# A change to a kernel

A Trainium2 kernel in raw Bass for eight cores. Each change is traced through the code before it is run; then its result is given, and at the end why.

## The inputs

From the reference program:

~~~python
kernel_name = 'mk_prb_d1_jaxref_1024_b3e958'
def setup_inputs(seed: int = 0):
    np.random.seed(seed)
    _w = jnp.asarray
    def _L0_attn_setup():
        import jax, jax.numpy as jnp
        import numpy as np
        EMBED_DIM = 1024
        NUM_HEADS = 16
        HEAD_DIM = EMBED_DIM // NUM_HEADS
        key = jax.random.key(seed)
        k1, k2, k3 = jax.random.split(key, 3)
        B, S, E = (2, 2048, EMBED_DIM)
        x = jax.random.normal(k1, (B, S, E), dtype=jnp.float32)
        w_qkv = jax.random.normal(k2, (3 * E, E), dtype=jnp.float32) * (1.0 / np.sqrt(E))
        w_out = jax.random.normal(k3, (E, E), dtype=jnp.float32) * (1.0 / np.sqrt(E))
        return {'x': x, 'w_qkv': w_qkv, 'w_out': w_out}
    _L0_attn_in = _L0_attn_setup()
    def _L0_ffn_setup():
        import jax, jax.numpy as jnp
        import numpy as np
        B, S, D, H, E, K = (4, 2048, 1024, 4096, 4, 2)
        key = jax.random.key(seed)
        ks = jax.random.split(key, 7)
        s1 = 1.0 / np.sqrt(D)
        s2 = 1.0 / np.sqrt(H)
        return {'x': jax.random.normal(ks[0], (B, S, D), jnp.float32), 'w1': jax.random.uniform(ks[1], (E, D, H), jnp.float32, -s1, s1), 'b1': jax.random.uniform(ks[2], (E, H), jnp.float32, -s1, s1), 'w2': jax.random.uniform(ks[3], (E, H, D), jnp.float32, -s2, s2), 'b2': jax.random.uniform(ks[4], (E, D), jnp.float32, -s2, s2), 'wr': jax.random.uniform(ks[5], (D, E), jnp.float32, -s1, s1), 'br': jax.random.uniform(ks[6], (E,), jnp.float32, -s1, s1)}
    _L0_ffn_in = _L0_ffn_setup()
    _d = {
        "L0_attn_x": _L0_attn_in["x"],
        "L0_attn_w_qkv": _L0_attn_in["w_qkv"],
        "L0_attn_w_out": _L0_attn_in["w_out"],
        "L0_ffn_w1": _L0_ffn_in["w1"],
        "L0_ffn_b1": _L0_ffn_in["b1"],
        "L0_ffn_w2": _L0_ffn_in["w2"],
        "L0_ffn_b2": _L0_ffn_in["b2"],
        "L0_ffn_wr": _L0_ffn_in["wr"],
        "L0_ffn_br": _L0_ffn_in["br"],
    }
    _x0 = _d["L0_attn_x"]
    _d["L0_attn_x"] = jax.random.normal(jax.random.fold_in(jax.random.key(seed), 1), (8, 2048, 1024), dtype=_x0.dtype)
    del _x0
    return _d
~~~

## The kernel

This version passes the check below. Parts that the changes do not touch are left out, as marked.

~~~python
import contextlib
import numpy as np
import concourse.bass as bass
import concourse.mybir as mybir
from concourse.bass_utils import run_bass_kernel_spmd
F32 = mybir.dt.float32
BF16 = mybir.dt.bfloat16
I32 = mybir.dt.int32
AF = mybir.ActivationFunctionType
ALU = mybir.AluOpType
AX = mybir.AxisListType
S = 2048
D = 1024
NE = 4
HID = 4096
NTS = 16
NDC = 8
NPAIR = 8
CAP = 1152
ENGINES = ("sync", "gpsimd", "tensor", "vector", "scalar")
class _Plan:
    def __init__(self):
        self.blocks = [{e: [] for e in ENGINES}]
        self.conds = {}
    def brk(self, cond=None):
        self.blocks.append({e: [] for e in ENGINES})
        if cond is not None:
            self.conds[len(self.blocks) - 1] = cond
    def emit(self, eng, fn):
        self.blocks[-1][eng].append(fn)
    def run(self, nc):
        for k, blk_ops in enumerate(self.blocks):
            if not any(blk_ops[e] for e in ENGINES):
                continue
            cond = self.conds.get(k)
            def body(e, ops):
                if cond is None:
                    for f in ops:
                        f(e)
                else:
                    with e.If(cond(e)):
                        for f in ops:
                            f(e)
            with nc.Block() as blk:
                for eng, add in (("sync", blk.sync), ("gpsimd", blk.gpsimd), ("tensor", blk.tensor),
                                 ("vector", blk.vector), ("scalar", blk.scalar)):
                    ops = blk_ops[eng]
                    if ops:
                        add(lambda e, ops=ops: body(e, ops))
def build_nc():
    nc = bass.Bass("TRN2", target_bir_lowering=False)
    x_h = nc.dram_tensor("x", [S, D], F32, kind="ExternalInput")
    wqk_h = nc.dram_tensor("wqk", [NPAIR, 128, 2048], F32, kind="ExternalInput")
    wv_h = nc.dram_tensor("wv", [2, 128, 4096], F32, kind="ExternalInput")
    wo_h = nc.dram_tensor("wo", [128, 8192], F32, kind="ExternalInput")
    w1_h = nc.dram_tensor("w1", [NE, D, HID], F32, kind="ExternalInput")
    b1_h = nc.dram_tensor("b1", [NE, HID], F32, kind="ExternalInput")
    w2_h = nc.dram_tensor("w2", [NE, HID, D], F32, kind="ExternalInput")
    b2_h = nc.dram_tensor("b2", [NE, D], F32, kind="ExternalInput")
    wr_h = nc.dram_tensor("wrt", [NE, D], F32, kind="ExternalInput")
    br_h = nc.dram_tensor("br", [NE], F32, kind="ExternalInput")
    y_h = nc.dram_tensor("y", [S, D], F32, kind="ExternalOutput")
    xn_h = nc.dram_tensor("xn_tm", [S, D], BF16, kind="Internal")
    perm_h = nc.dram_tensor("perm", [NE * S, 2], F32, kind="Internal")
    base = (nc.sbuf_base + 31) // 32 * 32
    def at(name, shape, dt, off):
        return nc.alloc_sbuf_tensor_at(name, shape, dt, offset=base + off)
    top = [0]
    def small(name, shape, dt=F32):
        size = 2 if dt == BF16 else 4
        for s in shape[1:]:
            size *= s
        t = at(name, shape, dt, top[0])
        top[0] += (size + 31) // 32 * 32
        return t
    ident = small("ident", [128, 128])
    tri = small("tri", [128, 128])
# ... lines 78 to 88 left out
    cm05 = small("cm05", [128, 1])
    br_bc = small("br_bc", [128, 4])
    bst = small("bst", [128, 48])
    mv = small("mv", [128, 32])
    std_a = small("std_a", [128, 16])
    r_a = small("r_a", [128, 16])
    nmr_a = small("nmr_a", [128, 16])
    lraw = small("lraw", [128, 128])
    lgt = small("lgt", [128, 64])
    m1a = small("m1a", [128, 16])
    b1st = at("b1st", [32, 512], F32, top[0])
    cmpa = small("cmpa", [128, 256])
    cmpb = small("cmpb", [128, 256])
    cnt = small("cnt", [128, 64])
    mask2 = small("mask2", [128, 64])
    exa = small("exa", [128, 64])
    g2a = small("g2a", [128, 64])
    Sa = small("Sa", [128, 16])
    rSa = small("rSa", [128, 16])
    agate = small("agate", [128, 64])
    coef = small("coef", [128, 128])
    tid_i = small("tid_i", [128, 16], I32)
    tid_f = small("tid_f", [128, 16])
    cumA = small("cumA", [128, 64])
    cumB = small("cumB", [128, 64])
    totf = small("totf", [128, 64])
    spf = small("spf", [128, 64])
    nef = small("nef", [128, 4])
    nmxf = small("nmxf", [128, 1])
    nmxi = small("nmxi", [128, 1], I32)
    unf = small("unf", [128, 64])
    posf = small("posf", [128, 64])
    slotf = small("slotf", [128, 64])
    slotn = small("slotn", [128, 64], I32)
    pay = small("pay", [128, 128])
    pgt = small("pgt", [128, 128])
    idx_sb = small("idx_sb", [128, 64], I32)
    gate_sb = small("gate_sb", [128, 64])
    SMALL = 14080
    assert top[0] <= SMALL, top[0]
    o_xn, o_v, o_g, o_qk = SMALL, SMALL + 32768, SMALL + 65536, SMALL + 81920
    o_p = o_qk + 16384
    o_cat = o_p + 24576
    o_wv = o_cat + 32768
    o_wp = o_wv + 16384
    o_xg = o_wp + 8192
    xn_fm = at("xn_fm", [128, NDC * S], BF16, o_xn)
    v_sb = at("v_sb", [128, NTS * NPAIR * 192], BF16, o_v)
    q_sb = [at(f"q{i}", [128, S], BF16, o_qk + 8192 * i) for i in range(2)]
    k_sb = [at(f"k{i}", [128, S], BF16, o_qk + 4096 + 8192 * i) for i in range(2)]
    p_sb = [at(f"p{i}", [128, 1024], BF16, o_p + 2048 * i) for i in range(3)]
    rcp = at("rcp", [128, 512], F32, o_p + 6144)
    coefT = at("coefT", [128, S], BF16, o_p + 20480)
    cat = at("cat", [128, NPAIR * S], BF16, o_cat)
    wv = [at(f"wv{i}", [128, 4096], BF16, o_wv + 8192 * i) for i in range(2)]
    wo = at("wo_sb", [128, 8192], BF16, o_wv)
    wp = [at(f"wp{i}", [128, 2048], BF16, o_wp + 4096 * i) for i in range(2)]
    wr_bc = at("wr_bc", [128, 4096], F32, o_xg)
    junk = at("junk", [128, 1024], BF16, o_xg + 16384)
    xt_off = [o_wv + 8192 + 4096 * t for t in range(2)] + [o_p + 4096 * t for t in range(6)] + \
        [o_cat + 4096 * t for t in range(8)]
    xt = [at(f"xt{t}", [128, 2048], F32, xt_off[t]) if t % 2 == 0 else None for t in range(NTS)]
    xr = [at(f"xr{i}", [128, 1024], F32, o) for i, o in
          enumerate((o_wp, o_wp + 4096, o_p + 16384))]
    w1b = [at(f"w1b{i}", [128, 4096], BF16, o_xn + 8192 * i) for i in range(4)]
    h_sb = at("h_sb", [128, 16 * CAP], BF16, o_v)
    gacc = at("gacc", [128, 1024], F32, o_v + 36864)
    c8 = at("c8", [8, 1024], F32, o_p + 16384)
    cst = at("cst", [128, 1024], BF16, o_wp + 6144)
    dst4 = [at(f"dst{i}", [128, 1024], F32, o_cat + 36864 + 4096 * i) for i in range(4)]
    gw = at("gw", [128, 4096], BF16, o_v + 40960)
    w2b = [at(f"w2b{i}", [128, 4096], BF16, o_qk + 8192 * i) for i in range(4)]
    yacc = at("yacc", [128, 9 * 1024], F32, o_cat)
    xg = at("xg", [128, 8 * CAP], BF16, o_xg)
    xstA = [at(f"xstA{i}", [128, 1024], BF16, o_p + 8192 + 2048 * i) for i in range(4)]
    xstB = [at(f"xstB{i}", [128, 1024], BF16, o_cat + 36864 + 2048 * i) for i in range(9)]
    assert o_xg + 18432 <= nc.sbuf_top - base, (o_xg + 18432, nc.sbuf_top - base)
    def xtile(ts):
        return xt[ts - ts % 2][:, (ts % 2) * 1024:(ts % 2 + 1) * 1024]
    P01 = nc.alloc_psum_tensor("P01", [128, 1024], F32)
    P23 = nc.alloc_psum_tensor("P23", [128, 1024], F32)
    P45 = nc.alloc_psum_tensor("P45", [128, 1024], F32)
    P67 = nc.alloc_psum_tensor("P67", [128, 1024], F32)
    SB = [P01, P23]
    FB = [P67[:, 0:512], P67[:, 512:1024]]
    ctx = contextlib.ExitStack()
    names = ["SX", "SWR", "SWO", "SXN", "SPM", "SPL", "SB2", "ST", "SV", "SS", "SG", "SXT", "SGW"]
    for pre, n in (("SXD", 8), ("SWV", 2), ("SWQ", 2), ("SXR", 3), ("SY", 3), ("SA", 2),
                   ("SGA", 9), ("SWA", 4), ("SWB", 4), ("SCD", 4)):
        names += [f"{pre}{i}" for i in range(n)]
    sem = {n: ctx.enter_context(nc.semaphore(n)) for n in names}
    C = {n: 0 for n in sem}
    P = _Plan()
    def W(eng, s, v):
        if v > 0:
            P.emit(eng, lambda e, s=s, v=v: e.wait_ge(sem[s], v))
    def I(eng, s, fn, n=1):
        if n >= 16 and C[s] > 0:
            W(eng, s, C[s])
        C[s] += n
        v = C[s]
        P.emit(eng, lambda e, fn=fn, s=s, n=n: fn(e).then_inc(sem[s], n))
        return v
    def E(eng, fn):
        P.emit(eng, fn)
    def VD(fn):
        E("vector", fn)
        E("vector", lambda v: v.drain())
    for j in range(8):
        I("sync", f"SXD{j}", lambda e, j=j: e.dma_start(
            xt[2 * j][:].rearrange("p (t d) -> p t d", d=1024),
            x_h.ap()[j * 256:(j + 1) * 256, :].rearrange("(t p) d -> p t d", p=128)), 16)
        if j == 0:
            v_b1 = I("sync", "SX", lambda e: e.dma_start(
                b1st[:].rearrange("r (k c) -> r k c", k=4),
                b1_h.ap().rearrange("k (r c) -> r k c", r=32)), 16)
            v_wr = I("sync", "SX", lambda e: e.dma_start(
                wr_bc[0:1, :], wr_h.ap().rearrange("(a k) d -> a (k d)", a=1)), 16)
            v_br = I("sync", "SWR", lambda e: e.dma_start(
                br_bc[:], bass.AP(br_h, 0, [[0, 128], [1, 4]])), 16)
    v_wq = {}
    def load_wqk(hp):
        v_wq[hp] = I("gpsimd", f"SWQ{hp % 2}", lambda g: g.dma_start(wp[hp % 2][:], wqk_h.ap()[hp]), 16)
    def load_wv(i):
        I("gpsimd", f"SWV{i}", lambda g: g.dma_start(wv[i][:], wv_h.ap()[i]), 16)
    def _consts1(g):
        g.memset(ident[:], 1.0)
# ... lines 216 to 221 left out
        g.memset(c0125[:], 0.125)
        g.drain()
        g.affine_select(out=ident[:], in_=ident[:], compare_op=ALU.is_equal,
                        fill=0.0, base=0, pattern=[[-1, 128]], channel_multiplier=1)
        return g.affine_select(out=identb[:], in_=identb[:], compare_op=ALU.is_equal,
                               fill=0.0, base=0, pattern=[[-1, 128]], channel_multiplier=1)
    def _consts2(g):
        g.memset(tri[:], 1.0)
        g.memset(tri_bf[:], 1.0)
        g.memset(bass.AP(v_sb, 64, [[NTS * NPAIR * 192, 128], [192, NTS * NPAIR], [1, 64]]), 1.0)
        g.memset(sel[:], 0.0)
        g.memset(lowt[:], 1.0)
        g.memset(lraw[:], 0.0)
        g.iota(tid_i[:], [[128, 16]], 0, 1)
        g.drain()
        for e_ in range(NE):
            g.memset(sel[:, e_ * 8 + e_:e_ * 8 + e_ + 1], 1.0 / 32.0)
        g.affine_select(out=tri[:], in_=tri[:], compare_op=ALU.is_gt, fill=0.0,
                        base=0, pattern=[[1, 128]], channel_multiplier=-1)
        g.affine_select(out=lowt[:].rearrange("p (e j) -> p e j", j=4),
                        in_=lowt[:].rearrange("p (e j) -> p e j", j=4),
                        compare_op=ALU.is_gt, fill=0.0, base=0,
                        pattern=[[1, 4], [-1, 4]], channel_multiplier=0)
        return g.affine_select(out=tri_bf[:], in_=tri_bf[:], compare_op=ALU.is_ge, fill=0.0,
                               base=0, pattern=[[1, 128]], channel_multiplier=-1)
    v_c1 = I("gpsimd", "SG", _consts1)
    load_wv(0)
    load_wqk(0)
    v_c2 = I("gpsimd", "SG", _consts2)
    W("scalar", "SG", v_c1)
    W("tensor", "SG", v_c1)
    W("tensor", "SX", v_b1)
    v_tr = 0
    for e_ in range(NE):
        v_tr = I("tensor", "ST", lambda t, e_=e_: t.transpose(
            P45[0:128, e_ * 32:(e_ + 1) * 32], b1st[0:32, e_ * 128:(e_ + 1) * 128], ident[0:32, 0:32]))
    W("scalar", "ST", v_tr)
    v_b1c = I("scalar", "SS", lambda s: s.activation(b1_sb[:], P45[:, 0:128], AF.Identity))
    W("tensor", "SX", v_wr)
    v_wb = {}
    for c in range(8):
        bank = (P45, P67)[c // 2 % 2][:, c % 2 * 512:(c % 2 + 1) * 512]
        if c == 0:
            W("tensor", "SS", v_b1c)
        if c >= 4:
            W("tensor", "SS", v_wb[c - 4])
        v_t = I("tensor", "ST", lambda t, c=c, bank=bank: t.matmul(
            bank, onesq[0:1, :], wr_bc[0:1, c * 512:(c + 1) * 512], start=True, stop=True))
        W("scalar", "ST", v_t)
# ... lines 271 to 282 left out
    done = set()
    mv3 = mv[:].rearrange("p (t c) -> p t c", c=2)
    def group(key, pre, mms, evict):
        def gen():
            b = bank_i[0] % 2
            bank_i[0] += 1
            W("tensor", *guard[b])
            for s, v in pre():
                W("tensor", s, v)
            for i, fn in enumerate(mms):
                f = lambda t, fn=fn: fn(t, FB[b])
                if i + 1 < len(mms):
                    E("tensor", f)
                else:
                    guard[b] = evict(FB[b], I("tensor", "ST", f))
                    done.add(key)
                yield
        return gen()
    def qk_group(hp, tt, isq, eng="vector"):
        w = wp[hp % 2]
        dst = (q_sb if isq else k_sb)[hp % 2]
        o = 0 if isq else 128
        def pre():
            return [(f"SWQ{hp % 2}", v_wq[hp])] + [xn_ev[ts] for ts in range(tt * 4, tt * 4 + 4)]
        mms = [lambda t, bank, dc=dc: t.matmul(
            bank, w[:, dc * 256 + o:dc * 256 + o + 128],
            xn_fm[:, dc * S + tt * 512:dc * S + (tt + 1) * 512],
            start=(dc == 0), stop=(dc == NDC - 1)) for dc in range(NDC)]
        def evict(bank, v):
            W("vector", "ST", v)
            e = I("vector", "SV", lambda d: d.tensor_copy(dst[:, tt * 512:(tt + 1) * 512], bank))
            (q_ev if isq else k_ev)[(hp, tt)] = ("SV", e)
            return ("SV", e)
        return group(("q" if isq else "k", hp, tt), pre, mms, evict)
    def v_group(half, ts, on_act):
        def pre():
            return [(f"SWV{half}", 16), xn_ev[ts]]
        mms = [lambda t, bank, dc=dc: t.matmul(
            bank, xn_fm[:, dc * S + ts * 128:dc * S + (ts + 1) * 128],
            wv[half][:, dc * 512:(dc + 1) * 512],
            start=(dc == 0), stop=(dc == NDC - 1)) for dc in range(NDC)]
        def evict(bank, v):
            dst = bass.AP(v_sb, (ts * NPAIR + half * 4) * 192,
                          [[NTS * NPAIR * 192, 128], [192, 4], [128, 2], [1, 64]])
            src = bank.rearrange("p (g h c) -> p g h c", g=4, h=2)
            if on_act:
                W("scalar", "ST", v)
                r = ("SS", I("scalar", "SS", lambda s: s.activation(dst, src, AF.Identity)))
            else:
                W("vector", "ST", v)
                r = ("SV", I("vector", "SV", lambda d: d.tensor_copy(dst, src)))
            v_ev[(half, ts)] = r
            return r
        return group(("v", half, ts), pre, mms, evict)
    def run_all(g):
        for _ in g:
            pass
    def logit(ts, k, half):
        if (ts, k, half) == (0, 0, 0):
            W("vector", "SS", v_wb[7])
            W("vector", "SWR", C["SWR"])
            W("vector", "SG", v_c2)
        if half == 0:
            E("vector", lambda v: v.drain())
        E("vector", lambda v: v.scalar_tensor_tensor(
            junk[:, half * 512:(half + 1) * 512], xtile(ts)[:, half * 512:(half + 1) * 512], mv[:, 2 * ts:2 * ts + 1],
            wr_bc[:, k * 1024 + half * 512:k * 1024 + (half + 1) * 512],
            ALU.subtract, ALU.mult,
            accum_out=lraw[:, half * 64 + ts * 4 + k:half * 64 + ts * 4 + k + 1]))
# ... lines 352 to 354 left out
        for ts in (2 * j, 2 * j + 1):
# ... lines 356 to 361 left out
        for ts in (2 * j, 2 * j + 1):
# ... lines 363 to 377 left out
    def norm_rows(ts, v_nm):
# ... lines 379 to 388 left out
        E("sync", lambda e: e.dma_start(
            xn_h.ap()[ts * 128:(ts + 1) * 128, :], xnb[ts % 4][:]).then_inc(sem["SXN"], 16))
    def transpose_in(ts):
        tb = SB[ts % 2]
        W("tensor", "SS", v_xn[ts])
        W("tensor", *trg[ts % 2])
        for dc in range(NDC):
            fn = (lambda t, dc=dc: t.matmul(
                tb[:, dc * 128:(dc + 1) * 128], xnb[ts % 4][:, dc * 128:(dc + 1) * 128],
                identb[:], start=True, stop=True))
            if dc < NDC - 1:
                E("tensor", fn)
            else:
                v_tr[ts] = I("tensor", "ST", fn)
    def transpose_out(ts):
        eng = "vector" if ts % 2 == 0 else "scalar"
        W(eng, "ST", v_tr[ts])
        dst = bass.AP(xn_fm, ts * 128, [[NDC * S, 128], [S, NDC], [1, 128]])
        src = SB[ts % 2][:].rearrange("p (c t) -> p c t", t=128)
        if ts % 2 == 0:
            xn_ev[ts] = ("SV", I("vector", "SV", lambda v: v.tensor_copy(dst, src)))
        else:
            xn_ev[ts] = ("SS", I("scalar", "SS", lambda s: s.activation(dst, src, AF.Identity)))
        trg[ts % 2] = xn_ev[ts]
# ... lines 413 to 442 left out
    v_qk, v_exp, v_msk, v_av = {}, {}, {}, {}
# ... lines 444 to 450 left out
    def geom(i):
        hp, qt, kb = steps[i]
        jd = max(kb - 4 * qt, 0)
        return hp, qt, kb, 128 * jd, 512 - 128 * jd
    def need(key):
        while key not in done:
            fill(1)
    def emit_qk(i):
        hp, qt, kb, qo, n = geom(i)
# ... lines 460 to 481 left out
        hp, qt, kb, qo, n = geom(i)
# ... lines 483 to 485 left out
        src = SB[i % 2][:].rearrange("p (h c) -> p h c", h=2)[:, :, 0:n]
        dst = p_sb[i % 3][:].rearrange("p (h c) -> p h c", h=2)[:, :, 0:n]
# ... lines 488 to 494 left out
    def emit_av(i):
        hp, qt, kb, qo, n = geom(i)
        if i in v_msk:
            W("tensor", "SV", v_msk[i])
        else:
            W("tensor", "SS", v_exp[i])
        half = hp // 4
        need(("v", half, kb))
        W("tensor", *v_ev[(half, kb)])
        if kb == 0:
            W("tensor", *last_mult[0])
        st, sp = kb == 0, kb == 4 * qt + 3
        p = p_sb[i % 3]
        o = (kb * NPAIR + hp) * 192
        for h in range(2):
            fn = (lambda t, h=h: t.matmul(
                P45[:, h * 512 + qo:(h + 1) * 512], v_sb[:, o + h * 64:o + h * 64 + 128],
                p[:, h * 512:h * 512 + n], start=st, stop=sp))
            if h == 0:
                E("tensor", fn)
            else:
                v_av[i] = I("tensor", "ST", fn)
        if sp:
            W("scalar", "ST", v_av[i])
            W("scalar", *last_mult[0])
            E("scalar", lambda s: s.activation(rcp[0:64, :], P45[64:128, 0:512], AF.Ln))
            v_ln = I("scalar", "SS", lambda s: s.activation(rcp[64:128, :], P45[0:64, 512:1024], AF.Ln))
            W("scalar", "SS", v_ln)
            v_rx = I("scalar", "SS", lambda s: s.activation(rcp[:], rcp[:], AF.Exp, scale=cneg1[:, 0:1]))
            W("vector", "SS", v_rx)
            if dveq:
                E("vector", lambda v: v.drain())
            v_m = 0
            for h in range(2):
                r = slice(h * 64, h * 64 + 64)
                v_m = I("vector", "SV", lambda v, r=r, h=h: v.tensor_tensor(
                    cat[r, hp * S + qt * 512:hp * S + (qt + 1) * 512],
                    P45[r, h * 512:(h + 1) * 512], rcp[r, :], ALU.mult))
            v_mult[(hp, qt)] = v_m
            last_mult[0] = ("SV", v_m)
    fq = []
    popped = [0]
    def fill(n):
        while n > 0 and fq:
            try:
                next(fq[0])
                popped[0] += 1
                n -= 1
            except StopIteration:
                fq.pop(0)
        assert n <= 0 or not fq
    dveq = []
    poolq = []
    for ts in (9, 10, 11, 12, 13, 14, 15, 4, 5, 6, 7):
        for k in range(NE):
            for half in range(2):
                dveq.append(lambda ts=ts, k=k, half=half: logit(ts, k, half))
    lgt3 = lgt[:].rearrange("p (t k) -> p t k", k=4)
    rt = {}
    def r_logits():
        E("vector", lambda v: v.drain())
        VD(lambda v: v.tensor_tensor(lgt[:], lraw[:, 0:64], lraw[:, 64:128], ALU.add))
        VD(lambda v: v.tensor_tensor(lgt3, lgt3, bass.AP(r_a, 0, [[16, 128], [1, 16], [0, 4]]), ALU.mult))
        VD(lambda v: v.tensor_tensor(lgt3, lgt3, bass.AP(br_bc, 0, [[4, 128], [0, 16], [1, 4]]), ALU.add))
    def r_max():
        VD(lambda v: v.tensor_reduce(m1a[:], lgt3, AX.X, ALU.max))
        v_d = I("vector", "SV", lambda v: v.tensor_tensor(
            g2a[:].rearrange("p (t k) -> p t k", k=4), lgt3,
            bass.AP(m1a, 0, [[16, 128], [1, 16], [0, 4]]), ALU.subtract))
        W("scalar", "SV", v_d)
        rt["ex"] = I("scalar", "SS", lambda s: s.activation(exa[:], g2a[:], AF.Exp))
    l_e = bass.AP(lgt, 0, [[64, 128], [4, 16], [1, 4], [0, 4]])
    l_j = bass.AP(lgt, 0, [[64, 128], [4, 16], [0, 4], [1, 4]])
    cmpa4 = cmpa[:].rearrange("p (t e j) -> p t e j", e=4, j=4)
    cmpb4 = cmpb[:].rearrange("p (t e j) -> p t e j", e=4, j=4)
    def r_cmp():
        E("vector", lambda v: v.tensor_tensor(cmpa4, l_j, l_e, ALU.is_gt))
        VD(lambda v: v.tensor_tensor(cmpb4, l_j, l_e, ALU.is_equal))
        VD(lambda v: v.tensor_tensor(cmpb4, cmpb4, bass.AP(lowt, 0, [[16, 128], [0, 16], [4, 4], [1, 4]]),
                                     ALU.mult))
        VD(lambda v: v.tensor_tensor(cmpa[:], cmpa[:], cmpb[:], ALU.add))
    def r_mask():
        VD(lambda v: v.tensor_reduce(cnt[:], cmpa[:].rearrange("p (q j) -> p q j", j=4), AX.X, ALU.add))
        VD(lambda v: v.tensor_single_scalar(mask2[:], cnt[:], 1.5, ALU.is_le))
    def r_gate():
        W("vector", "SS", rt["ex"])
        VD(lambda v: v.tensor_tensor(g2a[:], exa[:], mask2[:], ALU.mult))
        VD(lambda v: v.tensor_reduce(Sa[:], g2a[:].rearrange("p (t k) -> p t k", k=4), AX.X, ALU.add))
        VD(lambda v: v.reciprocal(rSa[:], Sa[:]))
    def r_gate2():
        VD(lambda v: v.tensor_tensor(
            agate[:].rearrange("p (t k) -> p t k", k=4), g2a[:].rearrange("p (t k) -> p t k", k=4),
            bass.AP(rSa, 0, [[16, 128], [1, 16], [0, 4]]), ALU.mult))
        coef3 = coef[:].rearrange("p (t k) -> p t k", k=8)
        E("vector", lambda v: v.memset(coef3[:, :, 4:8], 1.0))
        E("vector", lambda v: v.memset(coefT[:], 0.0))
        rt["coef"] = I("vector", "SV", lambda v: v.tensor_scalar(
            coef3[:, :, 0:4], agate[:].rearrange("p (t k) -> p t k", k=4), -1.0, 1.0, ALU.mult, ALU.add))
        fq.insert(1 if fq else 0, rank_group())
    def rank_group():
        def gen():
            bank_i[0] += bank_i[0] % 2
            bank_i[0] += 2
            W("tensor", *guard[0])
            W("tensor", *guard[1])
            W("tensor", "SV", rt["coef"])
            E("tensor", lambda t: t.matmul(FB[0][:, 0:64], tri[:], mask2[:], start=True, stop=True))
            v_rk = I("tensor", "ST", lambda t: t.matmul(FB[1][:, 0:64], onesq[:], mask2[:], start=True, stop=True))
            W("vector", "ST", v_rk)
            E("vector", lambda v: v.tensor_copy(spf[:], FB[0][:, 0:64]))
            v_e = I("vector", "SV", lambda v: v.tensor_copy(totf[:], FB[1][:, 0:64]))
            guard[0] = guard[1] = ("SV", v_e)
            dveq[0:0] = [r_cum, r_slot, r_slot2]
            yield
        return gen()
    def r_cum():
        E("vector", lambda v: v.drain())
        E("vector", lambda v: v.tensor_copy(tid_f[:], tid_i[:]))
        VD(lambda v: v.tensor_copy(cumA[:], totf[:]))
        bufs = [cumA, cumB]
        for lev in range(4):
            d = 4 << lev
            src, dst = bufs[lev % 2], bufs[(lev + 1) % 2]
            E("vector", lambda v, src=src, dst=dst, d=d: v.tensor_copy(dst[:, 0:d], src[:, 0:d]))
            VD(lambda v, src=src, dst=dst, d=d: v.tensor_tensor(
                dst[:, d:64], src[:, d:64], src[:, 0:64 - d], ALU.add))
    def r_slot():
        E("vector", lambda v: v.tensor_copy(nef[:], cumA[:, 60:64]))
        VD(lambda v: v.tensor_tensor(cumB[:], cumA[:], totf[:], ALU.subtract))
        E("vector", lambda v: v.tensor_reduce(nmxf[:], nef[:], AX.X, ALU.max))
        VD(lambda v: v.tensor_tensor(spf[:], spf[:], cumB[:], ALU.add))
        E("vector", lambda v: v.tensor_copy(nmxi[:], nmxf[:]))
        unf3 = unf[:].rearrange("p (ts k) -> p ts k", k=4)
        VD(lambda v: v.tensor_tensor(
            unf3, bass.AP(tid_f, 0, [[16, 128], [1, 16], [0, 4]]),
            bass.AP(nef, 0, [[4, 128], [0, 16], [1, 4]]), ALU.add))
        VD(lambda v: v.tensor_tensor(unf[:], unf[:], spf[:], ALU.subtract))
        VD(lambda v: v.tensor_tensor(spf[:], spf[:], unf[:], ALU.subtract))
        VD(lambda v: v.tensor_tensor(spf[:], spf[:], mask2[:], ALU.mult))
        VD(lambda v: v.tensor_tensor(posf[:], spf[:], unf[:], ALU.add))
    def r_slot2():
        posf3 = posf[:].rearrange("p (ts k) -> p ts k", k=4)
        slot3f = slotf[:].rearrange("p (ts k) -> p ts k", k=4)
        pay3 = pay[:].rearrange("p (q two) -> p q two", two=2)
        E("vector", lambda v: v.tensor_copy(
            bass.AP(pay, 0, [[128, 128], [8, 16], [2, 4]]),
            bass.AP(tid_f, 0, [[16, 128], [1, 16], [0, 4]])))
        E("vector", lambda v: v.tensor_copy(pay3[:, :, 1], agate[:]))
        for e_ in range(NE):
            E("vector", lambda v, e_=e_: v.tensor_scalar(
                slot3f[:, :, e_], posf3[:, :, e_], float(e_ * S), None, ALU.add))
        VD(lambda v: v.tensor_scalar(cmpb[:, 0:64], posf[:], CAP - 0.5, 16384.0, ALU.is_gt, ALU.mult))
        rt["slot"] = I("vector", "SV", lambda v: v.tensor_tensor(slotn[:], slotf[:], cmpb[:, 0:64], ALU.add))
        for q in range(64):
            poolq.append(lambda pace, q=q: scat_perm(q, pace))
        poolq.append(lambda pace: load_slots())
        for tt in range(4):
            fq.insert(1 if fq else 0, coef_group(tt))
    def scat_perm(q0, pace):
        if q0 == 0:
            W("gpsimd", "SV", rt["slot"])
            E("gpsimd", lambda g: rt.__setitem__("bound", g.to_reg(NE * S - 1)))
        W("gpsimd", "ST", pace)
        for q in (q0,):
            C["SPM"] += 16
            E("gpsimd", lambda g, q=q: g.indirect_dma_start(
                perm_h.ap(), bass.IndirectOffsetOnAxis(slotn[:, q:q + 1], 0),
                pay[:, 2 * q:2 * q + 2], None, bounds_check=rt["bound"],
                oob_is_err=False).then_inc(sem["SPM"], 16))
    def load_slots(n=CAP // 128):
        W("sync", "SPM", C["SPM"])
        for e_ in range(NE):
            C["SPL"] += 16
            E("sync", lambda e, e_=e_: e.dma_start(
                pgt[:, e_ * 32:e_ * 32 + 2 * n].rearrange("p (q two) -> p q two", two=2),
                perm_h.ap()[e_ * S:e_ * S + n * 128, :].rearrange("(q p) two -> p q two", p=128)
            ).then_inc(sem["SPL"], 16))
    def split_slots(n=CAP // 128):
        W("vector", "SPL", C["SPL"])
        pg = pgt[:].rearrange("p (e q two) -> p e q two", e=NE, two=2)
        i3 = idx_sb[:].rearrange("p (e q) -> p e q", e=NE)
        g3 = gate_sb[:].rearrange("p (e q) -> p e q", e=NE)
        E("vector", lambda v: v.tensor_copy(i3[:, :, 0:n], pg[:, :, 0:n, 0]))
        rt["idx"] = I("vector", "SV", lambda v: v.tensor_copy(g3[:, :, 0:n], pg[:, :, 0:n, 1]))
    def coef_group(tt):
        def gen():
            b = bank_i[0] % 2
            bank_i[0] += 1
            W("tensor", *guard[b])
            W("tensor", "SV", rt["coef"])
            v_t = 0
            for k in range(4):
                ts = tt * 4 + k
                v_t = I("tensor", "ST", lambda t, ts=ts, k=k: t.matmul(
                    FB[b][0:8, k * 128:(k + 1) * 128], coef[:, ts * 8:ts * 8 + 8], ident[:],
                    start=True, stop=True))
            sl = slice(tt * 512, (tt + 1) * 512)
            W("vector", "ST", v_t)
            VD(lambda v: v.tensor_copy(coefT[0:8, sl], FB[b][0:8, :]))
            E("vector", lambda v: v.tensor_tensor(coefT[64:72, sl], FB[b][0:8, :], coefT[0:8, sl], ALU.subtract))
            v_e = I("vector", "SV", lambda v: v.tensor_copy(coefT[32:40, sl], coefT[0:8, sl]))
            guard[b] = ("SV", v_e)
            rt["coefT"] = v_e
            yield
        return gen()
    for f in (r_logits, r_max, r_cmp, r_mask, r_gate, r_gate2):
        dveq.append(f)
    v_xr, v_yst, v_oe = {}, {}, {}
    def load_xr(ts):
        b = ts % 3
        if ts >= 3:
            W("sync", f"SY{b}", v_yst[ts - 3])
        v_xr[ts] = I("sync", f"SXR{b}", lambda e: e.dma_start(
            xr[b][:], x_h.ap()[ts * 128:(ts + 1) * 128, :]), 16)
    def store_y(ts, e):
        W("sync", "SV", e)
        v_yst[ts] = I("sync", f"SY{ts % 3}", lambda s: s.dma_start(
            y_h.ap()[ts * 128:(ts + 1) * 128, :], xr[ts % 3][:]), 16)
        if ts + 3 < NTS:
            load_xr(ts + 3)
    def o_group(ts, half):
        def pre():
            return [("SWO", 16), ("SV", v_mult[(NPAIR - 1, ts // 4)])]
        mms = [lambda t, bank, ec=ec: t.matmul(
            bank, cat[:, ec * S + ts * 128:ec * S + (ts + 1) * 128],
            wo[:, ec * 1024 + half * 512:ec * 1024 + (half + 1) * 512],
            start=(ec == 0), stop=(ec == NDC - 1)) for ec in range(NDC)]
        def evict(bank, v):
            if half == 0:
                W("vector", f"SXR{ts % 3}", v_xr[ts])
            W("vector", "ST", v)
            e = I("vector", "SV", lambda d: d.tensor_tensor(
                xr[ts % 3][:, half * 512:(half + 1) * 512], bank,
                xr[ts % 3][:, half * 512:(half + 1) * 512], ALU.add))
            if half == 1:
                store_y(ts, e)
            return ("SV", e)
        return group(("o", ts, half), pre, mms, evict)
    w1v, w2v, xgv = {}, {}, {}
    def emit_w1(step, b):
        e_, u = divmod(step, 2)
        w1v[(step, b)] = I("gpsimd", f"SWA{b}", lambda g: g.dma_start(
            w1b[b][:].rearrange("p (dc hh) -> p dc hh", hh=512),
            w1_h.ap()[e_, :, u * 2048 + b * 512:u * 2048 + (b + 1) * 512]
            .rearrange("(dc p) hh -> p dc hh", p=128)), 16)
    def emit_w2(step, b):
        e_, u = divmod(step, 2)
        r0 = u * 2048 + b * 512
        w2v[(step, b)] = I("gpsimd", f"SWB{b}", lambda g: g.dma_start(
            w2b[b][:].rearrange("p (hc d2) -> p hc d2", d2=1024),
            w2_h.ap()[e_, r0:r0 + 512, :].rearrange("(hc p) d2 -> p hc d2", p=128)), 16)
    def gather(q, t, buf, free=0):
        W("gpsimd", "SXT", free)
        return I("gpsimd", f"SGA{t}", lambda g: g.indirect_dma_start(
            buf[:], None, xn_h.ap(), bass.IndirectOffsetOnAxis(idx_sb[:, q:q + 1], 0)), 16)
    def transpose_rows(t, buf, v_ga):
        W("sync", f"SGA{t}", v_ga)
        C["SXT"] += 16
        E("sync", lambda s: s.dma_start_transpose(
            bass.AP(xg, t * 128, [[8 * CAP, 128], [CAP, 8], [1, 128]]), buf[:]).then_inc(sem["SXT"], 16))
    pair_fill = {hp: [] for hp in range(NPAIR)}
    for hp in range(NPAIR - 1):
# ... lines 757 to 763 left out
    def cost(i):
        hp, qt, kb, qo, n = geom(i)
        return 0.14 + 2 * n * 0.00095 + (2.0 if kb == 0 else 0.0)
# ... lines 767 to 770 left out
    first_rows = list(range(9))
    o_early = [[0, 1], [2, 3], [4]]
    for i in range(n_st):
        hp, qt, kb = steps[i]
        if qt == 0 and kb == 0:
            while fq and hp > 0:
                fill(1)
            fq.extend(g for g, _ in pair_fill[hp])
            tot = sum(u for _, u in pair_fill[hp])
            cum, csum_ = 0.0, sum(cost(k) for k in range(i, i + 40))
# ... lines 781 to 784 left out
            if hp == 4:
                W("gpsimd", "ST", C["ST"])
                I("gpsimd", "SWO", lambda g: g.dma_start(wo[:], wo_h.ap()), 16)
            if hp == NPAIR - 1:
                W("gpsimd", "ST", C["ST"])
# ... lines 790 to 792 left out
            emit_exp(i + 1)
        cum += cost(i)
        if hp < NPAIR - 1:
            fill(max(0, int(round(tot * min(1.0, cum / (0.92 * csum_)))) - popped[0]))
        else:
            fill(3 if kb else 10)
        dacc += 1.25
        while dacc >= 1.0:
            dacc -= 1.0
            if dveq:
                dveq.pop(0)()
        emit_av(i)
        if i % 2 and poolq:
            poolq.pop(0)(v_av[i])
        last = kb == 4 * qt + 3
        if hp == 5 and qt == 3 and kb == 8:
            assert not dveq and not poolq
            split_slots()
            W("gpsimd", "SV", rt["idx"])
            W("gpsimd", "SXN", C["SXN"])
        if hp == 6 and kb == 0 and qt != 1 and first_rows:
            W("gpsimd", "SXT", C["SXT"])
            W("gpsimd", "ST", v_av[i])
            for t in first_rows[:4]:
                transpose_rows(t, xstA[t % 4], gather(t, t, xstA[t % 4]))
            del first_rows[:4]
        if hp == NPAIR - 1 and last:
            if qt == 0:
                W("sync", "ST", C["ST"])
                W("sync", "SV", C["SV"])
                for ts in range(3):
                    load_xr(ts)
                emit_w1(0, 0)
                emit_w1(0, 1)
            if qt < 3:
                fq.extend(o_group(ts, half) for ts in o_early[qt] for half in range(2))
    xgv[0] = C["SXT"]
    while fq:
        fill(1)
    o_late = [ts for ts in range(NTS) if ts > o_early[2][-1]]
# ... lines 833 to 838 left out
    PH = [P45[:, 0:512], P45[:, 512:1024], P67[:, 0:512], P67[:, 512:1024]]
    PY = [P01, P23]
    def ffn(slot0, ntiles, first):
        n = 3 if ntiles % 3 == 0 else 2
        N = ntiles * 128 // n
        state = {"h": 0, "y": 0, "c": 0, "gw": 0, "ts": 0}
        geluv, evict, hblk, ylast = {}, {}, {}, {}
        def tile_q(e_, t):
            return e_ * 16 + slot0 // 128 + t
        def gathers(e_):
            return {t: gather(tile_q(e_, t), t, xstB[t], C["SXT"]) for t in range(ntiles)}
        def transposes(e_, v_ga):
            for t in range(ntiles):
                transpose_rows(t, xstB[t], v_ga[t])
            xgv[e_] = C["SXT"]
        def scatter(e_, t, v_st):
            W("gpsimd", "SV", v_st)
            if t == 0 and e_ > 0:
                W("gpsimd", "SA0", C["SA0"])
                W("gpsimd", "SA1", C["SA1"])
            if t == 0 and e_ == 3:
                for k in range(4):
                    W("gpsimd", f"SCD{k}", C[f"SCD{k}"])
            q = tile_q(e_, t)
            I("gpsimd", "SA%d" % (t % 2), lambda g: g.indirect_dma_start(
                y_h.ap(), bass.IndirectOffsetOnAxis(idx_sb[:, q:q + 1], 0),
                yacc[:, t * 1024:(t + 1) * 1024], None, compute_op=ALU.add), 16)
# ... lines 866 to 904 left out
        def py_next():
            i = state["y"]
            if i >= 2:
                W("tensor", "SV", evict[i - 2])
            state["y"] += 1
            return i, PY[i % 2]
        def g_rows(mms, add=False):
            i, pt = py_next()
            v_g = 0
# ... lines 914 to 963 left out
        def c_init():
            for b in range(3):
                W("vector", f"SY{b}", C[f"SY{b}"])
            E("vector", lambda v: v.memset(cst[:], 0.0))
            v_c8 = I("vector", "SV", lambda v: v.memset(c8[:], 0.0))
            W("sync", "SV", v_c8)
            I("sync", "SB2", lambda e: e.dma_start(c8[4:8, :], b2_h.ap()), 16)
            for b in range(3):
                W("gpsimd", f"SY{b}", C[f"SY{b}"])
        def load_gw(c):
            W("gpsimd", "ST", state["gw"])
            state["gwv"] = I("gpsimd", "SGW", lambda g: g.dma_start(
                gw[:].rearrange("p (hc d) -> p hc d", d=1024),
                w2_h.ap()[NE - 1, c * 512:(c + 1) * 512, :]
                .rearrange("(hc p) d -> p hc d", p=128)), 16)
        def c_final():
            E("vector", lambda v: v.drain())
            VD(lambda v: v.tensor_copy(cst[0:8, :], c8[:]))
            E("vector", lambda v: v.tensor_tensor(cst[32:40, :], c8[:], cst[0:8, :], ALU.subtract))
            state["cst"] = I("vector", "SV", lambda v: v.tensor_copy(cst[64:72, :], cst[0:8, :]))
            W("vector", "SXT", C["SXT"])
# ... lines 985 to 1003 left out
        def emit_y(step):
# ... lines 1005 to 1056 left out
            if first and step < 4:
                g_sum(NE - 1, v_ga)
            if first and step == 5:
                c_final()
        if not first:
            for b in range(4):
                emit_w1(0, b)
# ... lines 1064 to 1067 left out
        for step in range(8):
            e_, u = divmod(step, 2)
            v_ga = gathers(e_ + 1) if u == 1 and e_ < NE - 1 else None
            if step:
                W("gpsimd", "ST", ylast[step - 1])
# ... lines 1073 to 1075 left out
            if v_ga:
                W("sync", "ST", hblk[(step, 3)])
                transposes(e_ + 1, v_ga)
            if step < 7:
                for b in range(4):
                    W("gpsimd", "ST", hblk[(step, b)])
                    emit_w1(step + 1, b)
            emit_y(step)
        W("gpsimd", "SA0", C["SA0"])
        W("gpsimd", "SA1", C["SA1"])
    ffn(0, CAP // 128, True)
    P.brk(lambda e: e.value_load(nmxi[0:1, 0:1]) > CAP)
    v_sl = I("vector", "SV", lambda v: v.tensor_copy(slotn[:], slotf[:]))
    W("gpsimd", "SV", v_sl)
    for q in range(64):
        C["SPM"] += 16
        E("gpsimd", lambda g, q=q: g.indirect_dma_start(
            perm_h.ap(), bass.IndirectOffsetOnAxis(slotn[:, q:q + 1], 0),
            pay[:, 2 * q:2 * q + 2], None).then_inc(sem["SPM"], 16))
    load_slots(S // 128)
    split_slots(S // 128)
    W("gpsimd", "SV", rt["idx"])
    ffn(CAP, (S - CAP) // 128, False)
    P.run(nc)
    return nc, ctx
_CACHE = {}
def kernel(L0_attn_x, L0_attn_w_qkv, L0_attn_w_out, L0_ffn_w1, L0_ffn_b1,
           L0_ffn_w2, L0_ffn_b2, L0_ffn_wr, L0_ffn_br):
    if "nc" not in _CACHE:
        _CACHE["nc"] = build_nc()
    nc, _ctx = _CACHE["nc"]
    x = np.ascontiguousarray(np.asarray(L0_attn_x, dtype=np.float32))
    wqkv = np.asarray(L0_attn_w_qkv, dtype=np.float32)
    wout = np.asarray(L0_attn_w_out, dtype=np.float32)
# ... lines 1110 to 1125 left out
    res = run_bass_kernel_spmd(nc, in_maps, core_ids=list(range(8)))
    return np.stack([np.asarray(r["y"]) for r in res.results], axis=0)
~~~

## The check

Each version is built for the chip and then run in the instruction-level simulator with its race detector on. The run must end, and the outputs must be finite and agree with the reference within bounds. A version can fail by a data race, a semaphore race, a deadlock, NaN or inf, wrong values, a read of memory that it has not written, or a refusal by the build. The simulator fills memory that was never written with NaN and refuses most reads of bytes that still belong to an earlier tile.

## Change 1, to the kernel above

~~~diff
--- before.py
+++ after.py
@@ -61,7 +61,6 @@
     br_h = nc.dram_tensor("br", [NE], F32, kind="ExternalInput")
     y_h = nc.dram_tensor("y", [S, D], F32, kind="ExternalOutput")
     xn_h = nc.dram_tensor("xn_tm", [S, D], BF16, kind="Internal")
-    perm_h = nc.dram_tensor("perm", [NE * S, 2], F32, kind="Internal")
     base = (nc.sbuf_base + 31) // 32 * 32
     def at(name, shape, dt, off):
         return nc.alloc_sbuf_tensor_at(name, shape, dt, offset=base + off)
@@ -98,6 +97,7 @@
     m1a = small("m1a", [128, 16])
     b1st = at("b1st", [32, 512], F32, top[0])
     cmpa = small("cmpa", [128, 256])
+    iot_i = at("iot_i", [128, 128], I32, top[0])
     cmpb = small("cmpb", [128, 256])
     cnt = small("cnt", [128, 64])
     mask2 = small("mask2", [128, 64])
@@ -118,10 +118,13 @@
     nmxi = small("nmxi", [128, 1], I32)
     unf = small("unf", [128, 64])
     posf = small("posf", [128, 64])
-    slotf = small("slotf", [128, 64])
-    slotn = small("slotn", [128, 64], I32)
-    pay = small("pay", [128, 128])
-    pgt = small("pgt", [128, 128])
+    iotb = small("iotb", [128, 128], BF16)
+    posi = small("posi", [128, 64], I32)
+    hib = small("hib", [128, 64], BF16)
+    lob = small("lob", [128, 64], BF16)
+    g1b = small("g1b", [128, 64], BF16)
+    g2b = small("g2b", [128, 64], BF16)
+    g3b = small("g3b", [128, 64], BF16)
     idx_sb = small("idx_sb", [128, 64], I32)
     gate_sb = small("gate_sb", [128, 64])
     SMALL = 14080
@@ -145,6 +148,8 @@
     wp = [at(f"wp{i}", [128, 2048], BF16, o_wp + 4096 * i) for i in range(2)]
     wr_bc = at("wr_bc", [128, 4096], F32, o_xg)
     junk = at("junk", [128, 1024], BF16, o_xg + 16384)
+    ohB = at("ohB", [128, 64 * 80], BF16, o_xg)
+    ohA = [at(f"ohA{i}", [128, 2048], BF16, o_xg + 10240 + 4096 * i) for i in range(2)]
     xt_off = [o_wv + 8192 + 4096 * t for t in range(2)] + [o_p + 4096 * t for t in range(6)] + \
         [o_cat + 4096 * t for t in range(8)]
     xt = [at(f"xt{t}", [128, 2048], F32, xt_off[t]) if t % 2 == 0 else None for t in range(NTS)]
@@ -172,7 +177,7 @@
     SB = [P01, P23]
     FB = [P67[:, 0:512], P67[:, 512:1024]]
     ctx = contextlib.ExitStack()
-    names = ["SX", "SWR", "SWO", "SXN", "SPM", "SPL", "SB2", "ST", "SV", "SS", "SG", "SXT", "SGW"]
+    names = ["SX", "SWR", "SWO", "SXN", "SB2", "ST", "SV", "SS", "SG", "SXT", "SGW"]
     for pre, n in (("SXD", 8), ("SWV", 2), ("SWQ", 2), ("SXR", 3), ("SY", 3), ("SA", 2),
                    ("SGA", 9), ("SWA", 4), ("SWB", 4), ("SCD", 4)):
         names += [f"{pre}{i}" for i in range(n)]
@@ -233,7 +238,9 @@
         g.memset(lowt[:], 1.0)
         g.memset(lraw[:], 0.0)
         g.iota(tid_i[:], [[128, 16]], 0, 1)
+        g.iota(iot_i[:], [[1, 128]], 0, 0)
         g.drain()
+        g.tensor_copy(iotb[:], iot_i[:])
         for e_ in range(NE):
             g.memset(sel[:, e_ * 8 + e_:e_ * 8 + e_ + 1], 1.0 / 32.0)
         g.affine_select(out=tri[:], in_=tri[:], compare_op=ALU.is_gt, fill=0.0,
@@ -544,7 +551,6 @@
                 fq.pop(0)
         assert n <= 0 or not fq
     dveq = []
-    poolq = []
     for ts in (9, 10, 11, 12, 13, 14, 15, 4, 5, 6, 7):
         for k in range(NE):
             for half in range(2):
@@ -604,7 +610,8 @@
             E("vector", lambda v: v.tensor_copy(spf[:], FB[0][:, 0:64]))
             v_e = I("vector", "SV", lambda v: v.tensor_copy(totf[:], FB[1][:, 0:64]))
             guard[0] = guard[1] = ("SV", v_e)
-            dveq[0:0] = [r_cum, r_slot, r_slot2]
+            dveq[0:0] = [r_cum, r_slot, r_pos, r_hot, r_split] + [(lambda c=c: r_val(c)) for c in range(5)] + \
+                [(lambda e_=e_, k=k: r_low(e_, k)) for e_ in range(NE) for k in range(4)]
             yield
         return gen()
     def r_cum():
@@ -632,50 +639,71 @@
         VD(lambda v: v.tensor_tensor(spf[:], spf[:], unf[:], ALU.subtract))
         VD(lambda v: v.tensor_tensor(spf[:], spf[:], mask2[:], ALU.mult))
         VD(lambda v: v.tensor_tensor(posf[:], spf[:], unf[:], ALU.add))
-    def r_slot2():
-        posf3 = posf[:].rearrange("p (ts k) -> p ts k", k=4)
-        slot3f = slotf[:].rearrange("p (ts k) -> p ts k", k=4)
-        pay3 = pay[:].rearrange("p (q two) -> p q two", two=2)
-        E("vector", lambda v: v.tensor_copy(
-            bass.AP(pay, 0, [[128, 128], [8, 16], [2, 4]]),
-            bass.AP(tid_f, 0, [[16, 128], [1, 16], [0, 4]])))
-        E("vector", lambda v: v.tensor_copy(pay3[:, :, 1], agate[:]))
-        for e_ in range(NE):
-            E("vector", lambda v, e_=e_: v.tensor_scalar(
-                slot3f[:, :, e_], posf3[:, :, e_], float(e_ * S), None, ALU.add))
-        VD(lambda v: v.tensor_scalar(cmpb[:, 0:64], posf[:], CAP - 0.5, 16384.0, ALU.is_gt, ALU.mult))
-        rt["slot"] = I("vector", "SV", lambda v: v.tensor_tensor(slotn[:], slotf[:], cmpb[:, 0:64], ALU.add))
-        for q in range(64):
-            poolq.append(lambda pace, q=q: scat_perm(q, pace))
-        poolq.append(lambda pace: load_slots())
+    hot = junk
+    def r_pos():
+        VD(lambda v: v.tensor_copy(posi[:], posf[:]))
+        VD(lambda v: v.tensor_single_scalar(posi[:], posi[:], 7, ALU.arith_shift_right))
+        VD(lambda v: v.tensor_copy(hib[:], posi[:]))
+        VD(lambda v: v.scalar_tensor_tensor(lob[:], hib[:], -128.0, posf[:], ALU.mult, ALU.add))
         for tt in range(4):
             fq.insert(1 if fq else 0, coef_group(tt))
-    def scat_perm(q0, pace):
-        if q0 == 0:
-            W("gpsimd", "SV", rt["slot"])
-            E("gpsimd", lambda g: rt.__setitem__("bound", g.to_reg(NE * S - 1)))
-        W("gpsimd", "ST", pace)
-        for q in (q0,):
-            C["SPM"] += 16
-            E("gpsimd", lambda g, q=q: g.indirect_dma_start(
-                perm_h.ap(), bass.IndirectOffsetOnAxis(slotn[:, q:q + 1], 0),
-                pay[:, 2 * q:2 * q + 2], None, bounds_check=rt["bound"],
-                oob_is_err=False).then_inc(sem["SPM"], 16))
-    def load_slots(n=CAP // 128):
-        W("sync", "SPM", C["SPM"])
-        for e_ in range(NE):
-            C["SPL"] += 16
-            E("sync", lambda e, e_=e_: e.dma_start(
-                pgt[:, e_ * 32:e_ * 32 + 2 * n].rearrange("p (q two) -> p q two", two=2),
-                perm_h.ap()[e_ * S:e_ * S + n * 128, :].rearrange("(q p) two -> p q two", p=128)
-            ).then_inc(sem["SPL"], 16))
-    def split_slots(n=CAP // 128):
-        W("vector", "SPL", C["SPL"])
-        pg = pgt[:].rearrange("p (e q two) -> p e q two", e=NE, two=2)
-        i3 = idx_sb[:].rearrange("p (e q) -> p e q", e=NE)
-        g3 = gate_sb[:].rearrange("p (e q) -> p e q", e=NE)
-        E("vector", lambda v: v.tensor_copy(i3[:, :, 0:n], pg[:, :, 0:n, 0]))
-        rt["idx"] = I("vector", "SV", lambda v: v.tensor_copy(g3[:, :, 0:n], pg[:, :, 0:n, 1]))
+    def r_hot():
+        W("vector", "SG", v_c2)
+        VD(lambda v: v.tensor_tensor(
+            hot[:].rearrange("p (q t) -> p q t", t=16), bass.AP(hib, 0, [[64, 128], [1, 64], [0, 16]]),
+            bass.AP(iotb, 0, [[128, 128], [0, 64], [1, 16]]), ALU.is_equal))
+    def r_split():
+        VD(lambda v: v.tensor_copy(g1b[:], agate[:]))
+        VD(lambda v: v.tensor_tensor(cumA[:], agate[:], g1b[:], ALU.subtract))
+        VD(lambda v: v.tensor_copy(g2b[:], cumA[:]))
+        VD(lambda v: v.tensor_tensor(cumB[:], cumA[:], g2b[:], ALU.subtract))
+        VD(lambda v: v.tensor_copy(g3b[:], cumB[:]))
+    def r_val(c):
+        dst = bass.AP(ohB, c * 16, [[5120, 128], [80, 64], [1, 16]])
+        src = hot[:].rearrange("p (q t) -> p q t", t=16)
+        if c == 0:
+            E("vector", lambda v: v.tensor_scalar(dst, src, tid_f[:, 0:1], None, ALU.mult))
+        elif c == 1:
+            E("vector", lambda v: v.tensor_tensor(
+                bass.AP(ohB, c * 16, [[5120, 128], [320, 16], [80, 4], [1, 16]]),
+                hot[:].rearrange("p (s e t) -> p s e t", e=4, t=16),
+                bass.AP(iotb, 0, [[128, 128], [1, 16], [0, 4], [0, 16]]), ALU.mult))
+        else:
+            g = (g1b, g2b, g3b)[c - 2]
+            E("vector", lambda v: v.tensor_tensor(
+                dst, src, bass.AP(g, 0, [[64, 128], [1, 64], [0, 16]]), ALU.mult))
+    v_oh = {}
+    def r_low(e_, k):
+        if k == 0:
+            E("vector", lambda v: v.drain())
+            if e_ >= 2:
+                need(("oh", e_ - 2))
+                W("vector", "ST", v_oh[e_ - 2])
+        rt[("low", e_)] = I("vector", "SV", lambda v: v.tensor_tensor(
+            ohA[e_ % 2][:, k * 512:(k + 1) * 512].rearrange("p (s m) -> p s m", m=128),
+            bass.AP(iotb, 0, [[128, 128], [0, 4], [1, 128]]),
+            bass.AP(lob, k * 16 + e_, [[64, 128], [4, 4], [0, 128]]), ALU.is_equal))
+        if k == 3:
+            fq.insert(1 if fq else 0, oh_group(e_))
+    def oh_group(e_):
+        def pre():
+            return [("SV", rt[("low", e_)])]
+        mms = [lambda t, bank, ts=ts: t.matmul(
+            bank[:, 0:80], ohA[e_ % 2][:, ts * 128:(ts + 1) * 128],
+            ohB[:, (ts * 4 + e_) * 80:(ts * 4 + e_ + 1) * 80],
+            start=(ts == 0), stop=(ts == 15)) for ts in range(16)]
+        def evict(bank, v):
+            v_oh[e_] = v
+            W("vector", "ST", v)
+            VD(lambda d: d.tensor_copy(cmpa[:, 0:80], bank[:, 0:80]))
+            E("vector", lambda d: d.scalar_tensor_tensor(
+                cmpa[:, 80:96], cmpa[:, 16:32], 128.0, cmpa[:, 0:16], ALU.mult, ALU.add))
+            VD(lambda d: d.tensor_tensor(cmpa[:, 96:112], cmpa[:, 32:48], cmpa[:, 48:64], ALU.add))
+            E("vector", lambda d: d.tensor_copy(idx_sb[:, e_ * 16:(e_ + 1) * 16], cmpa[:, 80:96]))
+            rt["idx"] = I("vector", "SV", lambda d: d.tensor_tensor(
+                gate_sb[:, e_ * 16:(e_ + 1) * 16], cmpa[:, 96:112], cmpa[:, 64:80], ALU.add))
+            return ("SV", rt["idx"])
+        return group(("oh", e_), pre, mms, evict)
     def coef_group(tt):
         def gen():
             b = bank_i[0] % 2
@@ -802,15 +830,12 @@
             if dveq:
                 dveq.pop(0)()
         emit_av(i)
-        if i % 2 and poolq:
-            poolq.pop(0)(v_av[i])
         last = kb == 4 * qt + 3
-        if hp == 5 and qt == 3 and kb == 8:
-            assert not dveq and not poolq
-            split_slots()
+        if hp == 4 and qt == 3 and kb == 8:
+            assert not dveq and ("oh", NE - 1) in done
             W("gpsimd", "SV", rt["idx"])
             W("gpsimd", "SXN", C["SXN"])
-        if hp == 6 and kb == 0 and qt != 1 and first_rows:
+        if hp == 5 and kb == 0 and qt != 1 and first_rows:
             W("gpsimd", "SXT", C["SXT"])
             W("gpsimd", "ST", v_av[i])
             for t in first_rows[:4]:
@@ -1085,16 +1110,6 @@
         W("gpsimd", "SA1", C["SA1"])
     ffn(0, CAP // 128, True)
     P.brk(lambda e: e.value_load(nmxi[0:1, 0:1]) > CAP)
-    v_sl = I("vector", "SV", lambda v: v.tensor_copy(slotn[:], slotf[:]))
-    W("gpsimd", "SV", v_sl)
-    for q in range(64):
-        C["SPM"] += 16
-        E("gpsimd", lambda g, q=q: g.indirect_dma_start(
-            perm_h.ap(), bass.IndirectOffsetOnAxis(slotn[:, q:q + 1], 0),
-            pay[:, 2 * q:2 * q + 2], None).then_inc(sem["SPM"], 16))
-    load_slots(S // 128)
-    split_slots(S // 128)
-    W("gpsimd", "SV", rt["idx"])
     ffn(CAP, (S - CAP) // 128, False)
     P.run(nc)
     return nc, ctx
~~~

### Trace

1. The diff, in order.
 - `perm_h` (DRAM) goes.
 - `iot_i`, [128,128] I32, is placed at `top[0]` between `cmpa` and `cmpb`, without advancing `top`.
 - `slotf`, `slotn`, `pay`, `pgt` go; `iotb`, `posi`, `hib`, `lob`, `g1b`, `g2b`, `g3b` come.
 - `ohB` goes at o_xg, `ohA[0..1]` at o_xg+10240 and +14336.
 - Semaphores SPM and SPL go.
 - `_consts2` gains `g.iota(iot_i...)` before its drain and `g.tensor_copy(iotb, iot_i)` after it.
 - `poolq` goes; `dveq` gets r_pos, r_hot, r_split, 5 r_val and 16 r_low.
 - The scatter, load and split of slots is replaced by one-hot products and `oh_group` (banks FB[b], columns 0:80), which write idx_sb and gate_sb.
 - The first gathers move from hp 6 to hp 5, and their idx/SXN waits from hp 5 to hp 4.
 - The overflow block loses its rebuild of the slots.

2. Space in the small region. Removed: 256+256+512+512 = 1536 bytes. Added: 256 (iotb) + 256 (posi) + 5*128 = 1152 bytes. `top[0]` falls by 384, so `assert top[0] <= SMALL` still holds.

3. Who owns the bytes of `iot_i`? Let T be `top[0]` after `m1a`. `b1st = at("b1st", [32, 512], F32, top[0])` covers T..T+2048 on partitions 0-31 and does not advance `top`. `cmpa` takes T..T+1024. `iot_i` then starts at T+1024 and covers T+1024..T+1536 on all 128 partitions. `cmpb` takes T+1024..T+2048. So `iot_i` lies over `cmpb`, and also over `b1st` columns 256..383 on partitions 0-31.

4. Is the overlap with `cmpb` ordered? `cmpb` is first written in r_cmp on vector. The first `logit` did `W("vector", "SG", v_c2)`, and v_c2 comes with the last instruction of `_consts2`, after the iota's drain. The copy reading `iot_i` precedes that last instruction too, so the same wait covers it; this pair is not the main concern.

5. Is the overlap with `b1st` ordered? The accesses to `b1st` are these.
 - sync DMA write: `b1st[:].rearrange(...)` from b1_h, incrementing SX by 16. Nothing precedes it on sync except the issue of `SXD0`; it waits for nothing.
 - tensor reads: four transposes `b1st[0:32, e_ * 128:(e_ + 1) * 128]`, after SG >= v_c1 = 1 and SX >= 16. For e_=2 the columns are 256..383, exactly the 512 bytes of `iot_i`.
 - gpsimd write: `g.iota(iot_i[:], [[1, 128]], 0, 0)`.

 Waits on gpsimd before that iota: `_consts1` is emitted through `I("gpsimd", "SG", ...)` with n=1, so no wait. `load_wv(0)` has n=16 but C["SWV0"] is 0, so no wait. `load_wqk(0)` likewise has C["SWQ0"] = 0. `_consts2` again has n=1. The printed body of `_consts2` holds only memsets, iotas and drains. Thus gpsimd waits on neither SX (the DMA's landing) nor ST (the transposes) before the iota.

6. Does something order them the other way? That needs sync to wait on SG before the b1st DMA; tensor on SG >= 2 before the transposes would order the transposes alone. Sync issues its loads with no wait, and tensor waits for `v_c1` only, the value 1 given before `_consts2`. The unseen lines 216 to 221 sit inside `_consts1`, before its end; it is called on the queue before the load of b1_h need have landed, and the printed dependency structure has its waits in `W`, outside that function. In the old version this region was untouched by gpsimd: `cmpa` and `cmpb` were written only by vector, after SS >= `v_wb[7]`, which follows the transposes. That protection does not reach the new writer.

7. Consequences on each order. If the iota runs first and the DMA lands over it before the copy reads, `iotb` takes b1 bits as integers on partitions 0-31. If the DMA lands first and the iota runs before the e_=2 transpose, expert 2's b1 slice becomes small integers read as fp32, near zero. If all of iota and copy finish first, values are right, but the two writes remain unordered. The Trainium skill's big picture calls unsynchronised concurrent access to the same memory a real hazard between independent engines. The race exists on every schedule, whatever the values.

8. `ohB`/`ohA` against `wr_bc` and `junk`. `ohB` covers 0..10240 of o_xg, `ohA[0]` 10240..14336, `ohA[1]` 14336..18432. `hot = junk` is 16384..18432, under `ohA[1]`. r_val reads of `hot` are on vector; `r_low(0,0)` drains before anything, and `r_low(1,0)` drains again before writing `ohA[1]`. The logits' reads of `wr_bc` finish before r_logits' drain. Closed by these drains.

9. Reuse of `ohA`: r_low(2,0) does `need(("oh", 0))` and waits ST for `v_oh[0]`, the last of 16 matmuls; r_low(3,0) does the same with oh 1. Each covers its buffer.

10. `oh_group` evict: the copy to `cmpa[:, 0:80]` drains before 80:96 is computed; the next VD drains before `idx_sb` reads 80:96 and gate reads 96:112. Matmul operands are bf16 in SBUF, 128 by 80 columns, into one bank. Partition numbers, 0..15 and 0..127 are exact in bf16, and gates are split into three parts.

11. Moved gathers: the wait on `rt["idx"]` and SXN precedes them at hp 4, under `assert not dveq and ("oh", NE - 1) in done`. At hp 4, qt 3, kb 8 the step is 4*40+24+8 = 192. Queue entries total 88+6+3+2+5+16 = 120, at 1.25 per step. The initial `dacc` and start lines are left out, but 120 fits in 193 steps; whether the last oh_group is popped depends on partly unseen fills. Transposes into `xg` follow the gathers, which follow ST `v_av[i]`, beyond the oh matmuls.

12. Removed waits: SPM and SPL have no printed user left. The overflow block needs slots 1152..2047; each `oh_group` writes all 16 columns per expert, so idx_sb already holds them.

13. Weighing. The one-hot chain traces clean in the printed lines. The iota into `iot_i` against the b1st DMA and the expert-2 transpose is unordered on every schedule and occurs at the start of the run, before any wrong value could reach the output comparison. The forecast is a data race report in SBUF; wrong values would be a later symptom.

Verdict before the run: it fails with a data race (chance of passing: 4 in 100).

### Result

The version failed with a data race.

~~~text
RaceCondition: Single-core race (core 0)
WRITE(iot_i_68) without proper synchronization with prior op WRITE(b1st_66) that updates SX to 16, but this WRITE only waited on SX >= 0. The prior op is SDMA packets on HWDGE queue of SP (qSPDynamicHW) engines 0,1,2,3,4,5,6,7,8,9,10,11,12,13,14,15 (#1 on engine 0).
Prior Instruction I-171 :  SP DMACopy out=[dt.float32@b1st_66_set:[[512, 32], [128, 4], [1, 128]]] in=[dt.float32@b1_set:[[128, 32], [4096, 4], [1, 128]]] queue=qSPDynamicHW mode=Copy oob_is_err=True cce_op=AluOpType.bypass single_packet=False ant_dge_precooked=True  update:S[SX]+=16
Current Instruction I-417 :  PL Iota out=[dt.int32@iot_i_68_set:[[128, 128], [1, 128]]] pattern=[[1, 128]] base=0 channel_multiplier=0 
~~~

## Trying a fix

Step 5: the `iot_i_68` iota (I-417) waits on SX >= 0, while DMA I-171 into `b1st_66` brings SX to 16. The repair must give `iot_i` bytes outside `b1st`. Placed after `cmpb`, it borrows `cnt` and `mask2`, which vector writes only after SG >= `v_c2`.

~~~diff
--- before.py
+++ after.py
@@ -98,6 +98,6 @@
     b1st = at("b1st", [32, 512], F32, top[0])
     cmpa = small("cmpa", [128, 256])
+    cmpb = small("cmpb", [128, 256])
     iot_i = at("iot_i", [128, 128], I32, top[0])
-    cmpb = small("cmpb", [128, 256])
     cnt = small("cnt", [128, 64])
     mask2 = small("mask2", [128, 64])
~~~

`b1st` ends 2048 bytes after `m1a`, exactly where `iot_i` now starts, so neither the DMA nor the expert 2 transpose shares bytes with it. Its 512 bytes are `cnt` plus `mask2`, and `top[0]` is unchanged. r_mask writes them long after the copy into `iotb`. The remaining risk is a hidden fault in the untested one-hot chain, the earlier gathers or left-out lines; the printed orderings look closed, so a pass is more likely. Chance of passing: 77 in 100.

The patched version failed with a data race.

~~~text
RaceCondition: Single-core race (core 0)
WRITE(cmpa_67) without proper synchronization with prior op READ(cmpa_67) which is DVE instruction #378, but this WRITE is only synchronized with DVE instructions through #376.
Prior Instruction I-12247 : DVE TensorTensor out=[dt.float32@gate_sb_97_set+32:[[64, 128], [1, 16]]] in=[dt.float32@cmpa_67_set+96:[[256, 128], [1, 16]], dt.float32@cmpa_67_set+64:[[256, 128], [1, 16]]] op=AluOpType.add  update:S[SV]++1
Current Instruction I-12249 : DVE TensorCopy out=[dt.float32@cmpa_67_set:[[256, 128], [1, 80]]] in=[dt.float32@P67_set:[[1024, 128], [1, 80]]] 
  F
~~~

### A second try, on top of the first

The first fault is gone: the `iot_i` race no longer shows, and one it hid appears. In `oh_group`'s evict, DVE #378 (I-12247) adds `cmpa[:, 96:112]` and `cmpa[:, 64:80]` into `gate_sb` at offset 32, so it is e_=2. The next evict's copy (I-12249) rewrites `cmpa[:, 0:80]`, including 64:80. Nothing before that copy drains vector; it is synchronised only through #376. Its `W("vector", "ST", v)` waits for matmuls, not for this add. VD drains only after the copy, which does cover `cmpa[:, 80:96]` and 96:112. Step 10 checked order within one evict, not between two. The change's reuse of `cmpa` for every expert set this off. The repair needs a drain before each evict's copy; placed in the evict it holds whatever order fq gives.

~~~diff
--- before.py
+++ after.py
@@ -695,4 +695,5 @@
         def evict(bank, v):
             v_oh[e_] = v
+            E("vector", lambda d: d.drain())
             W("vector", "ST", v)
             VD(lambda d: d.tensor_copy(cmpa[:, 0:80], bank[:, 0:80]))
~~~

Every copy into `cmpa[:, 0:80]` now follows a drain that finishes the previous gate add. The drain waits on no semaphore, so it adds no deadlock and changes no count or space. The other reuses close: `hot` and `ohA` by r_low's drains and ST waits, `cumA` and `cumB` by VD. What remains untested is the gathers at hp 5, the transposes over `ohB` and `ohA`, and the numerical result; their printed waits look sufficient. Chance of passing: 77 in 100.

The patched version passed the check.

The run confirms both patches together under the simulator; the patched version was not run on a chip. The two patches cure the two races. In the first try, "The repair must give `iot_i` bytes outside `b1st`" is too strict: a wait on gpsimd for the four transposes, which themselves wait for the DMA, would also order the iota. In the second try, "The repair needs a drain" is too strict in the same way, since a wait that covers the gate add would also do. The drain adds no order for the gate add where one from `r_low` already lies between two evicts, and it gives up the overlap of a gate add with the next copy. "Nothing before that copy drains vector" is too wide: earlier VD calls drain, but none lies between that add and the copy. The printed lines show no other place to mend.

## Why change 1 failed

The rule comes from the messages and the code: when two engines, or an engine and a DMA, access the same bytes and at least one of them writes, the accesses must be ordered, here by semaphore waits. The Trainium skill's architecture page agrees that engines are ordered only by semaphores. In the starting kernel only vector wrote these bytes after `b1st`, through `cmpa` and `cmpb`, after `W("vector", "SS", v_wb[7])`, behind the transposes.

The second rule is the detector's: on vector, issue order alone does not let a write follow a read of the same bytes. A drain or a wait that covers the read must lie between them. In the starting kernel `cmpa` was not rewritten once per expert.

A chip could be harmed by the first race: a late DMA could corrupt the source of `iotb`, or the iota could overwrite expert 2's bias before its transpose. Neither outcome was observed in a run. Whether a chip would show the second race is not run either.

The trace in hindsight. The forecast was right. Step 5 decided it, with step 3's byte ranges.

Step 5 is false in "holds only memsets, iotas and drains": the printed `_consts2` also has `g.tensor_copy` and `affine_select`. Neither waits, so the finding stands. Step 6 is false in "Sync issues its loads with no wait": `I` adds a wait for SX >= 16 before the `wr_bc` load, which follows the `b1st` DMA on the same semaphore. The `b1st` DMA itself has none, so that finding stands too.

Step 10 checked drains only inside one group, and step 13 is false in "The one-hot chain traces clean in the printed lines". The run after the first try stopped on the reuse of `cmpa` from one group to the next.

The counts 384, 192 and 120 recount correctly. Step 11 rested on left-out start and fill lines. The patched version keeps the one-hot chain and the moved gathers, so its pass settles them for the simulator alone.

To carry over. When a scratch tile is placed at `top[0]` without advancing it, list every earlier tile placed the same way whose size reaches past that offset, and every later tile laid over the new one. Check that waits, direct or through another engine, or between two accesses of one engine an explicit drain, order the accesses to the shared bytes, among them the earlier tile's DMA and its readers before the new writer. When a scratch tile is reused by repeated groups, check the last read of one group against the first write of the next.
